# A change to a kernel

A Trainium2 kernel in raw Bass for eight cores. Each change is traced through the code before it is run; then its result is given, and at the end why.

## The inputs

From the reference program:

~~~python
kernel_name = 'mk_prb_d1_jaxref_4096_d99dc6'
def setup_inputs(seed: int = 0):
    np.random.seed(seed)
    _w = jnp.asarray
    def _L0_attn_setup():
        import jax, jax.numpy as jnp
        import numpy as np
        import math
        NUM_HEADS = 32
        HEAD_DIM = 128
        HIDDEN = NUM_HEADS * HEAD_DIM
        BATCH = 2
        SEQ = 2048
        def _alibi_slopes(n_heads):
            closest_pow2 = 2 ** math.floor(math.log2(n_heads))
            base = 2.0 ** (-2.0 ** (-(math.log2(closest_pow2) - 3)))
            slopes = [base ** i for i in range(1, closest_pow2 + 1)]
            if closest_pow2 != n_heads:
                extra_base = 2.0 ** (-2.0 ** (-(math.log2(2 * closest_pow2) - 3)))
                n_extra = min(closest_pow2, n_heads - closest_pow2)
                slopes += [extra_base ** i for i in range(1, 2 * n_extra + 1, 2)]
            return jnp.asarray(slopes, dtype=jnp.float32)
        key = jax.random.key(seed)
        k1, k2, k3, k4 = jax.random.split(key, 4)
        hidden_states = jax.random.normal(k1, (BATCH, SEQ, HIDDEN), dtype=jnp.float32)
        Wq = jax.random.normal(k2, (HIDDEN, HIDDEN), dtype=jnp.float32) * 0.02
        Wkv = jax.random.normal(k3, (HIDDEN, 2 * HEAD_DIM), dtype=jnp.float32) * 0.02
        Wo = jax.random.normal(k4, (HIDDEN, HIDDEN), dtype=jnp.float32) * 0.02
        return {'hidden_states': hidden_states, 'Wq': Wq, 'Wkv': Wkv, 'Wo': Wo}
    _L0_attn_in = _L0_attn_setup()
    def _L0_ffn_setup():
        import jax, jax.numpy as jnp
        import numpy as np
        BLOCK = 32
        key = jax.random.key(seed)
        k1, k2, k3 = jax.random.split(key, 3)
        B, S, I, O = (2, 2048, 4096, 4096)
        A = jax.random.normal(k1, (B, S, I), dtype=jnp.float32)
        w_q = jax.random.randint(k2, (O, I), 0, 255, dtype=jnp.int32)
        scales = jax.random.uniform(k3, (O, I // BLOCK), dtype=jnp.float32) * 0.05
        return {'A': A, 'w_q': w_q, 'scales': scales}
    _L0_ffn_in = _L0_ffn_setup()
    _d = {
        "L0_attn_hidden_states": _L0_attn_in["hidden_states"],
        "L0_attn_Wq": _L0_attn_in["Wq"],
        "L0_attn_Wkv": _L0_attn_in["Wkv"],
        "L0_attn_Wo": _L0_attn_in["Wo"],
        "L0_ffn_w_q": _L0_ffn_in["w_q"],
        "L0_ffn_scales": _L0_ffn_in["scales"],
    }
    _x0 = _d["L0_attn_hidden_states"]
    _d["L0_attn_hidden_states"] = jax.random.normal(jax.random.fold_in(jax.random.key(seed), 1), (4, 2048, 4096), dtype=_x0.dtype)
    del _x0
    return _d
~~~

## The kernel

This version passes the check below.

~~~python
import math
from contextlib import ExitStack
import numpy as np
import ml_dtypes
import concourse.bass as bass
import concourse.mybir as mybir
from concourse.bass_utils import run_bass_kernel_spmd
F32 = mybir.dt.float32
BF16 = mybir.dt.bfloat16
I32 = mybir.dt.int32
AF = mybir.ActivationFunctionType
ALU = mybir.AluOpType
B, S, D = 4, 2048, 4096
NH, HD = 32, 128
NT = 16
NOB = D // 128
ATT_SCALE = 1.0 / math.sqrt(HD)
BIG = 3.0e38
def _alibi_slopes(n_heads):
    cp2 = 2 ** math.floor(math.log2(n_heads))
    base = 2.0 ** (-2.0 ** (-(math.log2(cp2) - 3)))
    slopes = [base ** i for i in range(1, cp2 + 1)]
    if cp2 != n_heads:
        eb = 2.0 ** (-2.0 ** (-(math.log2(2 * cp2) - 3)))
        ne = min(cp2, n_heads - cp2)
        slopes += [eb ** i for i in range(1, 2 * ne + 1, 2)]
    return slopes
SLOPES = [float(s) for s in _alibi_slopes(NH)]
def pos_of(j):
    return 3 - j if j < 4 else j
def j_at(p):
    return 3 - p if p < 4 else p
def key_slot(t):
    return 2 * j_at(t) if t < 8 else 2 * (t - 8) + 1
def load_blocks(half):
    return [2 * j_at(p) + half for p in range(8)] + [2 * i + 1 - half for i in range(8)]
ORDER = [7, 0, 6, 1, 5, 2, 4, 3]
ITEMS = [(h, j) for h in range(NH) for j in ORDER]
NI = len(ITEMS)
LAG = 4
NORM = 2
def chunks_of(j):
    n = 256 * (j + 1)
    return [(0, n)] if n <= 1024 else [(0, 1024), (1024, n)]
def groups_of(j):
    n = 2 * j + 2
    return [(0, n)] if n <= 8 else [(0, n // 2), (n // 2, n)]
CH0, GR0 = [0], [0]
for _h, _j in ITEMS:
    CH0.append(CH0[-1] + len(chunks_of(_j)))
    GR0.append(GR0[-1] + len(groups_of(_j)))
NCH, NGR = CH0[NI], GR0[NI]
Q_FILL = {4: [(0, 0)], 6: [(1, 0)], 8: [(0, 1)], 9: [(1, 1)], 10: [(2, 0)], 11: [(2, 1)],
          12: [(3, 0)], 13: [(3, 1)], 15: [(4, 0)], 16: [(4, 1)]}
NH1 = 5
QG = []
for _t in range(NT + 1):
    QG += Q_FILL.get(_t, [])
NQ1 = len(QG)
QG += [(h, qc) for h in range(NH1, NH) for qc in range(2)]
QIDX = {g: i for i, g in enumerate(QG)}
PAIR = 9
QSTEPS = (len(QG) - NQ1) // 2 * PAIR
def q_done(h):
    return max(QIDX[(h, 0)], QIDX[(h, 1)]) + 1
def q_upto(g):
    if g < 0:
        return 0
    p, r = g // PAIR, g % PAIR + 1
    return min((len(QG) - NQ1) * 32, 64 * p + (r * 8 if r <= 4 else 32 + (r - 4) * 32 // 5))
FF0 = QSTEPS + 4
NSTEP = NI + LAG + 1
def f_upto(g):
    if g < NI:
        return max(0, (g + 1 - FF0) * 32 // (NI - FF0))
    return 32 + (g + 1 - NI) * 32 // (NSTEP - NI)
def build_rel(half):
    out = np.zeros((128, 2048), dtype=np.float64)
    qi = np.arange(128)[:, None]
    for s in range(16):
        off = (s // 2 * 2 + half if s % 2 == 0 else s // 2 * 2 + 1 - half) * 128
        k = off + np.arange(128)[None, :] - (14 + half) * 128 - qi
        out[:, s * 128:(s + 1) * 128] = np.where(k <= 0, k, -1e30)
    return out.astype(np.float32)
BASE = 16512
O_XNT = BASE
O_QAT = O_XNT + 65536
O_KT = O_QAT + 65536
O_VT = O_KT + 4096
O_WQ = O_VT + 4096
O_R = O_WQ + 16384
O_SB = O_R + 8192
O_PB = O_SB + 12288
O_PT = O_PB + 12288
O_SM = O_PT + 18432
def build_nc():
    nc = bass.Bass("TRN2", target_bir_lowering=False)
    x_d = nc.dram_tensor("x", [S, D], F32, kind="ExternalInput").ap()
    xT_d = nc.dram_tensor("xT", [D, 1024], F32, kind="ExternalInput").ap()
    wq_d = nc.dram_tensor("wq", [NH, 128, 32 * 128], F32, kind="ExternalInput").ap()
    wkv_d = nc.dram_tensor("wkv", [128, 32 * 256], F32, kind="ExternalInput").ap()
    wo_d = nc.dram_tensor("wo", [NOB, 128, 32 * 128], F32, kind="ExternalInput").ap()
    wqi_d = nc.dram_tensor("wqi", [NOB, 128, 32 * 128], I32, kind="ExternalInput").ap()
    scales_d = nc.dram_tensor("scales", [128, D], F32, kind="ExternalInput").ap()
    ident_d = nc.dram_tensor("ident", [128, 128], F32, kind="ExternalInput").ap()
    rel_d = nc.dram_tensor("rel", [128, 2048], F32, kind="ExternalInput").ap()
    out_d = nc.dram_tensor("out", [D, 1024], F32, kind="ExternalOutput").ap()
    at = nc.alloc_sbuf_tensor_at
    xnt = at("xnt", [128, 32 * 1024], BF16, offset=O_XNT)
    qat = at("qat", [128, NH * 1024], BF16, offset=O_QAT)
    kt = at("kt", [128, 2048], BF16, offset=O_KT)
    vt = at("vt", [128, 2048], BF16, offset=O_VT)
    wqs = at("wqs", [128, 2 * D], BF16, offset=O_WQ)
    xblk = at("xblk", [128, 3 * D], F32, offset=O_QAT + 8 * 2048)
    xn_tm = at("xn_tm", [128, 2 * D], BF16, offset=O_R)
    wkvb = at("wkvb", [128, 32 * 256], BF16, offset=O_R + 16384)
    xnto = at("xnto", [128, 2 * D], BF16, offset=O_R + 32768)
    knat = at("knat", [128, 2 * 128], BF16, offset=O_R + 49152)
    rel = at("rel_s", [128, 2048], F32, offset=O_R)
    sb = at("sb", [128, 3072], F32, offset=O_SB)
    pb = at("pb", [128, 2 * 2048 + 2 * 1024], BF16, offset=O_PB)
    pt = at("pt", [128, 18 * 512], BF16, offset=O_PT)
    wit = [at("wit0", [128, D], BF16, offset=O_WQ), at("wit1", [128, D], BF16, offset=O_R),
           at("wit2", [128, D], BF16, offset=O_PB)]
    wot = [at("wot0", [128, D], BF16, offset=O_WQ + 8192), at("wot1", [128, D], BF16, offset=O_SB),
           at("wot2", [128, D], BF16, offset=O_PT), at("wot3", [128, D], BF16, offset=O_PT + 8192)]
    xo = [at("xo0", [128, 1024], F32, offset=O_SB + 8192), at("xo1", [128, 1024], F32, offset=O_PB + 8192),
          at("xo2", [128, 1024], F32, offset=O_KT)]
    ident = at("ident_s", [128, 128], BF16, offset=O_SM)
    sct = at("sct", [128, 3 * 128], F32, offset=O_SM + 256)
    lnst = at("lnst", [128, 2 * 48], F32, offset=O_SM + 1792)
    lnag = at("lnag", [128, 2 * 2], F32, offset=O_SM + 2176)
    lnmv = at("lnmv", [128, 2 * 4], F32, offset=O_SM + 2208)
    mx = at("mx", [128, 4 * 2], F32, offset=O_SM + 2240)
    sm = at("sm", [128, 4], F32, offset=O_SM + 2272)
    rc = at("rc", [128, 4], F32, offset=O_SM + 2304)
    with ExitStack() as stk:
        sem = lambda name: stk.enter_context(nc.semaphore(name))
        ld = [sem(f"ld{i}") for i in range(3)]
        ident_ld = sem("ident_ld")
        wkv_ld = sem("wkv_ld")
        rel_ld = sem("rel_ld")
        sc_ld = [sem(f"sc_ld{i}") for i in range(3)]
        wq_ld = [sem(f"wq_ld{i}") for i in range(2)]
        wo_ld = [sem(f"wo_ld{i}") for i in range(4)]
        wi_ld = [sem(f"wi_ld{i}") for i in range(3)]
        xt_ld = [sem(f"xt_ld{i}") for i in range(3)]
        so = [sem(f"so{i}") for i in range(3)]
        ln_step = sem("ln_step")
        ln_var = sem("ln_var")
        ln_std = sem("ln_std")
        ln_ok = sem("ln_ok")
        xn_ok = sem("xn_ok")
        tr_ok = sem("tr_ok")
        xe_ok = sem("xe_ok")
        kv_ok = sem("kv_ok")
        ke_ok = sem("ke_ok")
        kt_ok = sem("kt_ok")
        kte_ok = sem("kte_ok")
        q_ok = sem("q_ok")
        qa_ok = sem("qa_ok")
        qv_ok = sem("qv_ok")
        sc_ok = sem("sc_ok")
        mx_ok = sem("mx_ok")
        ex_ok = sem("ex_ok")
        rc_ok = sem("rc_ok")
        pn_ok = sem("pn_ok")
        pt_ok = sem("pt_ok")
        pe_ok = sem("pe_ok")
        av_ok = sem("av_ok")
        ao_ok = sem("ao_ok")
        d0_ok = sem("d0_ok")
        dq_ok = sem("dq_ok")
        of_ok = sem("of_ok")
        oo_ok = sem("oo_ok")
        cmb_ok = sem("cmb_ok")
        st1 = ExitStack()
        en = st1.enter_context
        psKV = en(nc.psum_tensor("psKV", [128, 1024], F32))
        psKT = en(nc.psum_tensor("psKT", [128, 1024], BF16))
        en(nc.psum_tensor("ps_pad", [128, 512], F32))
        psT = en(nc.psum_tensor("psT", [128, 2048], BF16))
        psV = en(nc.psum_tensor("psV", [128, 512], F32))
        psQ = en(nc.psum_tensor("psQ", [128, 512], F32))
        st1.close()
        st2 = ExitStack()
        psS = st2.enter_context(nc.psum_tensor("psS", [128, 2048], F32))
        st2.close()
        st3 = ExitStack()
        psE = st3.enter_context(nc.psum_tensor("psE", [128, 4096], F32))
        st3.close()
        def q_bank(i):
            return psV if i < NQ1 and i % 2 == 1 else psQ
        def p_slice(g, n):
            p0 = g // 2 % 2 * 2048 if g % 2 == 0 else 4096 + g // 2 % 2 * 1024
            return pb[:, p0:p0 + n]
        def s_slice(g, a, b):
            s0 = 0 if g % 2 == 0 else 2048
            return sb[:, s0 + a:s0 + b]
        def e_bank(ob, half):
            bank = ((7, 1), (2, 3))[ob % 2][half]
            return psE[:, bank * 512:(bank + 1) * 512]
        def sync_program(e):
            for t in range(NT):
                if t >= 3:
                    e.wait_ge(xn_ok, t - 2)
                s = 2 - t % 3
                e.dma_start(out=xblk[:, s * D:(s + 1) * D], in_=x_d[t * 128:(t + 1) * 128, :]).then_inc(ld[t % 3], 16)
            for ob in range(3):
                e.dma_start(out=sct[:, ob * 128:(ob + 1) * 128],
                            in_=scales_d[:, ob * 128:(ob + 1) * 128]).then_inc(sc_ld[ob], 16)
            e.wait_ge(tr_ok, 4 * 15)
            e.dma_start(out=rel[:], in_=rel_d).then_inc(rel_ld, 16)
            for ob in range(NOB + 1):
                if ob < NOB:
                    if ob >= 3:
                        e.wait_ge(so[ob % 3], 16 * (ob // 3))
                    if ob == 0:
                        e.wait_ge(ex_ok, NI)
                    if ob == 1:
                        e.wait_ge(pt_ok, NGR)
                    if ob == 2:
                        e.wait_ge(sc_ok, NCH)
                    e.dma_start(out=xo[ob % 3][:], in_=xT_d[ob * 128:(ob + 1) * 128, :]).then_inc(xt_ld[ob % 3], 16)
                    if ob + 3 < NOB:
                        if ob == 0:
                            e.wait_ge(d0_ok, 4)
                        else:
                            e.wait_ge(dq_ok, ob)
                        e.dma_start(out=sct[:, (ob % 3) * 128:(ob % 3 + 1) * 128],
                                    in_=scales_d[:, (ob + 3) * 128:(ob + 4) * 128]).then_inc(sc_ld[ob % 3], 16)
                if ob >= 1:
                    o = ob - 1
                    e.wait_ge(cmb_ok, 2 * (o + 1))
                    e.dma_start(out=out_d[o * 128:(o + 1) * 128, :], in_=xo[o % 3][:]).then_inc(so[o % 3], 16)
            for i in range(3):
                e.wait_ge(so[i], 16 * ((NOB - i + 2) // 3))
        def gpsimd_program(e):
            e.dma_start(out=ident[:], in_=ident_d).then_inc(ident_ld, 16)
            e.wait_ge(ld[0], 16)
            e.dma_start(out=wkvb[:], in_=wkv_d).then_inc(wkv_ld, 16)
            e.wait_ge(ld[2], 16)
            for h in range(NH):
                if h >= 2:
                    e.wait_ge(q_ok, q_done(h - 2))
                e.dma_start(out=wqs[:, (h % 2) * D:(h % 2 + 1) * D], in_=wq_d[h]).then_inc(wq_ld[h % 2], 16)
            e.wait_ge(q_ok, q_done(NH - 2))
            e.dma_start(out=wit[0][:], in_=wqi_d[0]).then_inc(wi_ld[0], 16)
            e.wait_ge(q_ok, q_done(NH - 1))
            e.dma_start(out=wot[0][:], in_=wo_d[0]).then_inc(wo_ld[0], 16)
            e.wait_ge(mx_ok, NCH)
            e.dma_start(out=wit[1][:], in_=wqi_d[1]).then_inc(wi_ld[1], 16)
            e.wait_ge(ex_ok, NI)
            e.dma_start(out=wot[1][:], in_=wo_d[1]).then_inc(wo_ld[1], 16)
            e.wait_ge(pt_ok, NGR)
            e.dma_start(out=wit[2][:], in_=wqi_d[2]).then_inc(wi_ld[2], 16)
            e.wait_ge(av_ok, 2 * NH)
            for ob in range(2, 4):
                e.dma_start(out=wot[ob][:], in_=wo_d[ob]).then_inc(wo_ld[ob], 16)
            for ob in range(3, NOB):
                e.wait_ge(of_ok, ob - 2)
                e.dma_start(out=wit[ob % 3][:], in_=wqi_d[ob]).then_inc(wi_ld[ob % 3], 16)
                if ob + 1 < NOB:
                    e.wait_ge(oo_ok, ob - 2)
                    e.dma_start(out=wot[(ob + 1) % 4][:], in_=wo_d[ob + 1]).then_inc(wo_ld[(ob + 1) % 4], 16)
        def vector_program(e):
            def ln_stats(t):
                s, b2 = 2 - t % 3, t % 2
                e.wait_ge(ld[t % 3], 16 * (t // 3 + 1))
                for c in range(8):
                    ins = e.bn_stats(lnst[:, b2 * 48 + c * 6:b2 * 48 + (c + 1) * 6],
                                     xblk[:, s * D + c * 512:s * D + (c + 1) * 512])
                ins.then_inc(ln_step, 1)
                e.wait_ge(ln_step, 3 * t + 1)
                if t >= 2:
                    e.wait_ge(xn_ok, t - 1)
                e.bn_aggr(lnag[:, b2 * 2:(b2 + 1) * 2], lnst[:, b2 * 48:(b2 + 1) * 48]).then_inc(ln_step, 1)
                e.wait_ge(ln_step, 3 * t + 2)
                e.tensor_scalar(lnmv[:, b2 * 4:b2 * 4 + 1], lnag[:, b2 * 2 + 1:b2 * 2 + 2],
                                1e-5, None, ALU.add).then_inc(ln_var, 1)
                e.wait_ge(ln_std, t + 1)
                e.reciprocal(lnmv[:, b2 * 4 + 2:b2 * 4 + 3], lnmv[:, b2 * 4 + 1:b2 * 4 + 2]).then_inc(ln_step, 1)
                e.wait_ge(ln_step, 3 * t + 3)
                e.scalar_tensor_tensor(lnmv[:, b2 * 4 + 3:b2 * 4 + 4], lnag[:, b2 * 2:b2 * 2 + 1], -1.0,
                                       lnmv[:, b2 * 4 + 2:b2 * 4 + 3], ALU.mult, ALU.mult).then_inc(ln_ok, 1)
            def kv_evict(t):
                e.wait_ge(kv_ok, t + 1)
                if t >= 2:
                    e.wait_ge(kt_ok, t - 1)
                k0 = t % 2 * 512
                s = key_slot(t)
                e.tensor_copy(knat[:, t % 2 * 128:(t % 2 + 1) * 128], psKV[:, k0:k0 + 128])
                e.tensor_copy(vt[:, s * 128:(s + 1) * 128], psKV[:, k0 + 128:k0 + 256]).then_inc(ke_ok, 1)
            def kt_evict(t):
                s = key_slot(t)
                e.wait_ge(kt_ok, t + 1)
                e.tensor_copy(kt[:, s * 128:(s + 1) * 128], psKT[:, t % 2 * 128:(t % 2 + 1) * 128]).then_inc(kte_ok, 1)
            ln_stats(0)
            for t in range(NT + 1):
                if t + 1 < NT:
                    ln_stats(t + 1)
                if t >= 2:
                    kt_evict(t - 2)
                if t >= 1:
                    kv_evict(t - 1)
            kt_evict(NT - 1)
            def q_evict(i):
                h, qc = QG[i]
                e.wait_ge(q_ok, i + 1)
                e.tensor_scalar(qat[:, h * 1024 + qc * 512:h * 1024 + (qc + 1) * 512], psQ[:],
                                ATT_SCALE / SLOPES[h], None, ALU.mult).then_inc(qv_ok, 1)
            def row_min(g, k):
                h, j = ITEMS[g]
                c = CH0[g] + k
                a, b = chunks_of(j)[k]
                n = 256 * (j + 1)
                e.wait_ge(sc_ok, c + 1)
                if k == 0 and g >= 2:
                    e.wait_ge(ex_ok, g - 1)
                if c == 0:
                    e.wait_ge(rel_ld, 16)
                if k == 1:
                    e.wait_ge(mx_ok, c)
                prev = BIG if k == 0 else mx[:, g % 4 * 2:g % 4 * 2 + 1]
                e.tensor_tensor_reduce(s_slice(g, a, b), psS[:, c % 2 * 1024:c % 2 * 1024 + b - a],
                                       rel[:, 2048 - n + a:2048 - n + b], -SLOPES[h], prev, ALU.add, ALU.min,
                                       mx[:, g % 4 * 2 + k:g % 4 * 2 + k + 1]).then_inc(mx_ok, 1)
            def row_reciprocal(g):
                e.wait_ge(ex_ok, g + 1)
                e.reciprocal(rc[:, g % 4:g % 4 + 1], sm[:, g % 4:g % 4 + 1]).then_inc(rc_ok, 1)
            def normalise(g):
                n = 256 * (ITEMS[g][1] + 1)
                e.wait_ge(rc_ok, g + 1)
                e.tensor_scalar(p_slice(g, n), p_slice(g, n), rc[:, g % 4:g % 4 + 1], None,
                                ALU.mult).then_inc(pn_ok, 1)
            def av_evict(i):
                h, lo = i // 2, i % 2
                q0 = h * 1024 + (0 if lo else 512)
                e.wait_ge(av_ok, i + 1)
                e.tensor_copy(qat[:, q0:q0 + 512], psV[:]).then_inc(ao_ok, 1)
            def dequant_part(k):
                e.wait_ge(wi_ld[0], 16)
                e.wait_ge(sc_ld[0], 16)
                w = wit[0][:, k * 1024:(k + 1) * 1024].rearrange("p (t c) -> p t c", c=128)
                sc = bass.AP(sct, 0, [[3 * 128, 128], [0, 8], [1, 128]])
                e.scalar_tensor_tensor(w, w, 128.0, sc, ALU.subtract, ALU.mult).then_inc(d0_ok, 1)
            for g in range(NSTEP):
                for i in range(NQ1, len(QG)):
                    if q_upto(g - 2) < (i - NQ1 + 1) * 32 <= q_upto(g - 1):
                        q_evict(i)
                if g < NI:
                    row_min(g, 0)
                if NORM <= g < NI + NORM:
                    row_reciprocal(g - NORM)
                if g < NI and len(chunks_of(ITEMS[g][1])) == 2:
                    row_min(g, 1)
                if NORM <= g < NI + NORM:
                    normalise(g - NORM)
                if g >= 8 and g % 8 == LAG - 1:
                    av_evict(2 * (g // 8 - 1))
                if g >= 8 and g % 8 == LAG:
                    av_evict(2 * (g // 8 - 1) + 1)
                if QSTEPS <= g < QSTEPS + 4:
                    dequant_part(g - QSTEPS)
            def dequant(ob):
                b3 = ob % 3
                e.wait_ge(wi_ld[b3], 16 * (ob // 3 + 1))
                e.wait_ge(sc_ld[b3], 16 * (ob // 3 + 1))
                w = wit[b3][:].rearrange("p (t c) -> p t c", c=128)
                sc = bass.AP(sct, b3 * 128, [[3 * 128, 128], [0, 32], [1, 128]])
                e.scalar_tensor_tensor(w, w, 128.0, sc, ALU.subtract, ALU.mult).then_inc(dq_ok, 1)
            def combine(ob, half):
                xt = xo[ob % 3][:, half * 512:(half + 1) * 512]
                if ob == 0:
                    e.wait_ge(oo_ok, 1)
                else:
                    e.wait_ge(of_ok, ob + 1)
                e.wait_ge(xt_ld[ob % 3], 16 * (ob // 3 + 1))
                e.tensor_tensor(xt, e_bank(ob, half), xt, ALU.add).then_inc(cmb_ok, 1)
            dequant(1)
            for ob in range(NOB):
                if ob + 2 < NOB:
                    dequant(ob + 2)
                combine(ob, 0)
                combine(ob, 1)
        def scalar_program(e):
            def std(t):
                b2 = t % 2
                e.wait_ge(ln_var, t + 1)
                e.activation(lnmv[:, b2 * 4 + 1:b2 * 4 + 2], lnmv[:, b2 * 4:b2 * 4 + 1], AF.Sqrt).then_inc(ln_std, 1)
            def normed(t):
                s, b2 = 2 - t % 3, t % 2
                e.wait_ge(ln_ok, t + 1)
                if t >= 2:
                    e.wait_ge(tr_ok, 4 * (t - 1))
                e.activation(xn_tm[:, b2 * D:(b2 + 1) * D], xblk[:, s * D:(s + 1) * D], AF.Identity,
                             bias=lnmv[:, b2 * 4 + 3:b2 * 4 + 4], scale=lnmv[:, b2 * 4 + 2:b2 * 4 + 3]
                             ).then_inc(xn_ok, 1)
            def q_evict(h, qc):
                i = QIDX[(h, qc)]
                e.wait_ge(q_ok, i + 1)
                e.mul(qat[:, h * 1024 + qc * 512:h * 1024 + (qc + 1) * 512], q_bank(i)[:],
                      ATT_SCALE / SLOPES[h]).then_inc(qa_ok, 1)
            std(0)
            normed(0)
            for t in range(NT + 1):
                if t < NT:
                    if t >= 10:
                        e.wait_ge(kv_ok, t - 1)
                    for gr in range(4):
                        if gr == 3 and t + 1 < NT:
                            std(t + 1)
                        e.wait_ge(tr_ok, t * 4 + gr + 1)
                        if t < 8:
                            dst = bass.AP(xnt, (gr * 8) * 1024 + t * 128, [[32 * 1024, 128], [1024, 8], [1, 128]])
                        else:
                            dst = bass.AP(xnto, t % 2 * D + gr * 1024, [[2 * D, 128], [128, 8], [1, 128]])
                        e.copy(dst, psT[:, gr % 2 * 1024:(gr % 2 + 1) * 1024].rearrange("p (i c) -> p i c", c=128)
                               ).then_inc(xe_ok, 1)
                    if t + 1 < NT:
                        normed(t + 1)
                for h, qc in Q_FILL.get(t, []):
                    q_evict(h, qc)
            def exps(g):
                h, j = ITEMS[g]
                n = 256 * (j + 1)
                k = len(chunks_of(j)) - 1
                e.wait_ge(mx_ok, CH0[g + 1])
                if g >= 4:
                    e.wait_ge(pt_ok, GR0[g - 3])
                e.activation(p_slice(g, n), s_slice(g, 0, n), AF.Exp, bias=mx[:, g % 4 * 2 + k:g % 4 * 2 + k + 1],
                             scale=-1.0, accum_out=sm[:, g % 4:g % 4 + 1]).then_inc(ex_ok, 1)
            def pt_evict(g, k):
                h, j = ITEMS[g]
                i = GR0[g] + k
                a, b = groups_of(j)[k]
                e.wait_ge(pt_ok, i + 1)
                if k == 0 and g % 8 < 2 and h >= 1:
                    e.wait_ge(av_ok, 2 * (h - 1) + 1 + g % 8)
                c0 = a * 512 + (j - 4) * 128 if j >= 4 else (18 - b) * 512 + (3 - j) * 128
                e.copy(bass.AP(pt, c0, [[18 * 512, 128], [512, b - a], [1, 128]]),
                       psT[:, i % 2 * 1024:i % 2 * 1024 + (b - a) * 128].rearrange("p (i c) -> p i c", c=128)
                       ).then_inc(pe_ok, 1)
            for g in range(NI + LAG):
                if g >= LAG:
                    for k in range(len(groups_of(ITEMS[g - LAG][1]))):
                        pt_evict(g - LAG, k)
                if g < NI:
                    exps(g)
        def tensor_program(e):
            def q_matmul(i, dt):
                h, qc = QG[i]
                if dt == 0:
                    e.wait_ge(wq_ld[h % 2], 16 * (h // 2 + 1))
                    if NQ1 > i >= 2:
                        e.wait_ge(qa_ok, i - 1)
                    if i >= NQ1:
                        e.wait_ge(qa_ok, NQ1)
                    if i > NQ1:
                        e.wait_ge(qv_ok, i - NQ1)
                w0 = h % 2 * D + dt * 128
                ins = e.matmul(q_bank(i)[:], wqs[:, w0:w0 + 128],
                               xnt[:, dt * 1024 + qc * 512:dt * 1024 + (qc + 1) * 512],
                               start=(dt == 0), stop=(dt == 31))
                if dt == 31:
                    ins.then_inc(q_ok, 1)
            def x_transposes(t, gr):
                gid = t * 4 + gr
                if gr == 0:
                    e.wait_ge(xn_ok, t + 1)
                if gid == 0:
                    e.wait_ge(ident_ld, 16)
                if gid >= 2:
                    e.wait_ge(xe_ok, gid - 1)
                for i in range(8):
                    x0 = t % 2 * D + (gr * 8 + i) * 128
                    ins = e.transpose(psT[:, gid % 2 * 1024 + i * 128:gid % 2 * 1024 + (i + 1) * 128],
                                      xn_tm[:, x0:x0 + 128], ident[:])
                ins.then_inc(tr_ok, 1)
            def k_transpose(t):
                e.wait_ge(ke_ok, t + 1)
                if t >= 2:
                    e.wait_ge(kte_ok, t - 1)
                e.transpose(psKT[:, t % 2 * 128:(t % 2 + 1) * 128], knat[:, t % 2 * 128:(t % 2 + 1) * 128],
                            ident[:]).then_inc(kt_ok, 1)
            def kv_product(t, d0, d1):
                if d0 == 0:
                    e.wait_ge(xe_ok, 4 * (t + 1))
                    if t == 0:
                        e.wait_ge(wkv_ld, 16)
                    if t >= 2:
                        e.wait_ge(ke_ok, t - 1)
                for dt in range(d0, d1):
                    if t < 8:
                        lhsT = xnt[:, dt * 1024 + t * 128:dt * 1024 + (t + 1) * 128]
                    else:
                        lhsT = xnto[:, t % 2 * D + dt * 128:t % 2 * D + (dt + 1) * 128]
                    ins = e.matmul(psKV[:, t % 2 * 512:t % 2 * 512 + 256], lhsT, wkvb[:, dt * 256:(dt + 1) * 256],
                                   start=(dt == 0), stop=(dt == 31))
                if d1 == 32:
                    ins.then_inc(kv_ok, 1)
            for t in range(NT + 1):
                if t < NT:
                    x_transposes(t, 0)
                    x_transposes(t, 1)
                if t >= 2:
                    k_transpose(t - 2)
                if t >= 1:
                    kv_product(t - 1, 0, 10)
                if t < NT:
                    x_transposes(t, 2)
                if t >= 1:
                    kv_product(t - 1, 10, 20)
                if t < NT:
                    x_transposes(t, 3)
                if t >= 1:
                    kv_product(t - 1, 20, 32)
                for h, qc in Q_FILL.get(t, []):
                    for dt in range(32):
                        if t == NT and dt == 20:
                            k_transpose(NT - 1)
                        q_matmul(QIDX[(h, qc)], dt)
            def scores(g):
                h, j = ITEMS[g]
                p0 = h * 1024 + pos_of(j) * 128
                if g % 8 == 0 and h < NH1:
                    e.wait_ge(qa_ok, q_done(h))
                if g % 8 == 0 and h >= NH1:
                    e.wait_ge(qv_ok, q_done(h) - NQ1)
                if g == 0:
                    e.wait_ge(kte_ok, NT)
                for k, (a, b) in enumerate(chunks_of(j)):
                    c = CH0[g] + k
                    if c >= 2:
                        e.wait_ge(mx_ok, c - 1)
                    for k0 in range(a, b, 512):
                        k1 = min(b, k0 + 512)
                        ins = e.matmul(psS[:, c % 2 * 1024 + k0 - a:c % 2 * 1024 + k1 - a], qat[:, p0:p0 + 128],
                                       kt[:, k0:k1], start=True, stop=True)
                    ins.then_inc(sc_ok, 1)
            def p_transposes(g):
                h, j = ITEMS[g]
                n = 256 * (j + 1)
                e.wait_ge(pn_ok, g + 1)
                for k, (a, b) in enumerate(groups_of(j)):
                    gid = GR0[g] + k
                    if gid >= 2:
                        e.wait_ge(pe_ok, gid - 1)
                    for i in range(b - a):
                        kb = a + i if j >= 4 else b - 1 - i
                        ins = e.transpose(psT[:, gid % 2 * 1024 + i * 128:gid % 2 * 1024 + (i + 1) * 128],
                                          p_slice(g, n)[:, kb * 128:(kb + 1) * 128], ident[:])
                    ins.then_inc(pt_ok, 1)
            def by_v(i):
                h, lo = i // 2, i % 2
                e.wait_ge(pe_ok, GR0[8 * h + 7 + lo])
                if i >= 1:
                    e.wait_ge(ao_ok, i)
                nkb = 8 if lo else 16
                for kb in range(nkb):
                    if lo:
                        w = (4 - kb // 2) * 128
                        rhs, o0 = pt[:, (17 - kb) * 512:(17 - kb) * 512 + w], 0
                    else:
                        o0 = max(0, kb // 2 - 4) * 128
                        rhs, w = pt[:, kb * 512 + o0:(kb + 1) * 512], 512 - o0
                    ins = e.matmul(psV[:, o0:o0 + w], vt[:, kb * 128:(kb + 1) * 128], rhs,
                                   start=(kb == 0), stop=(kb == nkb - 1))
                ins.then_inc(av_ok, 1)
            def f_matmul(ob, dt, half, first, final):
                return e.matmul(e_bank(ob, half), wit[ob % 3][:, dt * 128:(dt + 1) * 128],
                                xnt[:, dt * 1024 + half * 512:dt * 1024 + (half + 1) * 512], start=first, stop=final)
            for g in range(NSTEP):
                if g < NI:
                    scores(g)
                if g >= 8 and g % 8 == LAG - 1:
                    by_v(2 * (g // 8 - 1))
                if g >= 8 and g % 8 == LAG:
                    by_v(2 * (g // 8 - 1) + 1)
                if LAG <= g < NI + LAG:
                    p_transposes(g - LAG)
                for m in range(q_upto(g - 1) if g else 0, q_upto(g)):
                    q_matmul(NQ1 + m // 32, m % 32)
                for m in range(f_upto(g - 1), f_upto(g)):
                    if m == 0:
                        e.wait_ge(d0_ok, 4)
                        e.wait_ge(qv_ok, len(QG) - NQ1)
                    if m == 32:
                        e.wait_ge(mx_ok, NCH)
                    ins = f_matmul(0, m % 32, m // 32, m % 32 == 0, False)
                    if m == 63:
                        ins.then_inc(of_ok, 1)
            for ob in range(NOB):
                e.wait_ge(wo_ld[ob % 4], 16 * (ob // 4 + 1))
                if ob == 0:
                    e.wait_ge(ao_ok, 2 * NH)
                if ob == 1:
                    e.wait_ge(mx_ok, NCH)
                if ob >= 2:
                    e.wait_ge(cmb_ok, 2 * (ob - 1))
                for h in range(NH):
                    for half in range(2):
                        ins = e.matmul(e_bank(ob, half), wot[ob % 4][:, h * 128:(h + 1) * 128],
                                       qat[:, h * 1024 + half * 512:h * 1024 + (half + 1) * 512],
                                       start=(ob > 0 and h == 0), stop=(ob == 0 and h == NH - 1))
                ins.then_inc(oo_ok, 1)
                if ob == 0:
                    continue
                e.wait_ge(dq_ok, ob)
                for dt in range(32):
                    for half in range(2):
                        ins = f_matmul(ob, dt, half, False, dt == 31)
                ins.then_inc(of_ok, 1)
        with nc.Block() as block:
            block.sync(sync_program)
            block.gpsimd(gpsimd_program)
            block.vector(vector_program)
            block.scalar(scalar_program)
            block.tensor(tensor_program)
    mybir.codegen_inst_isa_subclasses(nc)
    return nc
def _feature_order():
    return np.arange(D).reshape(128, 32).T.reshape(-1)
def _tiled(w, cols):
    runs = w.shape[1] // cols
    return np.ascontiguousarray(w.reshape(128, 32, runs, cols).transpose(2, 0, 1, 3)).reshape(runs, 128, 32 * cols)
def kernel(L0_attn_hidden_states, L0_attn_Wq, L0_attn_Wkv, L0_attn_Wo,
           L0_ffn_w_q, L0_ffn_scales):
    x = np.asarray(L0_attn_hidden_states, dtype=np.float32)
    wq = _tiled(np.asarray(L0_attn_Wq, dtype=np.float32), 128)
    wkv = _tiled(np.asarray(L0_attn_Wkv, dtype=np.float32), 256)[0]
    wo = np.asarray(L0_attn_Wo, dtype=np.float32)
    wo = np.ascontiguousarray(wo.reshape(NH, 128, NOB, 128).transpose(2, 1, 0, 3)).reshape(NOB, 128, NH * 128)
    wqi = _tiled(np.asarray(L0_ffn_w_q, dtype=np.int32).T, 128)
    scales = np.ascontiguousarray(np.asarray(L0_ffn_scales, dtype=np.float32).T)
    nc = build_nc()
    in_maps = []
    for c in range(8):
        b, half = c // 2, c % 2
        perm = np.concatenate([np.arange(t * 128, (t + 1) * 128) for t in load_blocks(half)])
        in_maps.append({
            "x": np.ascontiguousarray(x[b][perm][:, _feature_order()]),
            "xT": np.ascontiguousarray(x[b][perm[:1024]].T),
            "wq": wq, "wkv": wkv, "wo": wo, "wqi": wqi, "scales": scales,
            "ident": np.eye(128, dtype=np.float32),
            "rel": build_rel(half),
        })
    res = run_bass_kernel_spmd(nc, in_maps, core_ids=list(range(8)))
    out = np.empty((B, S, D), dtype=np.float32)
    for c in range(8):
        b, half = c // 2, c % 2
        oc = np.asarray(res.results[c]["out"], dtype=np.float32)
        for i, t in enumerate(load_blocks(half)[:8]):
            out[b, t * 128:(t + 1) * 128, :] = oc[:, i * 128:(i + 1) * 128].T
    return out
~~~

## The check

Each version is built for the chip and then run in the instruction-level simulator with its race detector on. The run must end, and the outputs must be finite and agree with the reference within bounds. A version can fail by a data race, a semaphore race, a deadlock, NaN or inf, wrong values, a read of memory that it has not written, or a refusal by the build. The simulator fills memory that was never written with NaN and refuses most reads of bytes that still belong to an earlier tile.

## Change 1, to the kernel above

~~~diff
--- before.py
+++ after.py
@@ -50,8 +50,8 @@
     CH0.append(CH0[-1] + len(chunks_of(_j)))
     GR0.append(GR0[-1] + len(groups_of(_j)))
 NCH, NGR = CH0[NI], GR0[NI]
-Q_FILL = {4: [(0, 0)], 6: [(1, 0)], 8: [(0, 1)], 9: [(1, 1)], 10: [(2, 0)], 11: [(2, 1)],
-          12: [(3, 0)], 13: [(3, 1)], 15: [(4, 0)], 16: [(4, 1)]}
+Q_FILL = {4: [(0, 0)], 5: [(1, 0)], 8: [(0, 1)], 9: [(1, 1)], 10: [(2, 0)], 11: [(2, 1)],
+          12: [(3, 0)], 13: [(3, 1)], 14: [(4, 0)], 16: [(4, 1)]}
 NH1 = 5
 QG = []
 for _t in range(NT + 1):
@@ -61,6 +61,8 @@
 QIDX = {g: i for i, g in enumerate(QG)}
 PAIR = 9
 QSTEPS = (len(QG) - NQ1) // 2 * PAIR
+def q_tile(h):
+    return max(t for t in Q_FILL for f, _ in Q_FILL[t] if f == h)
 def q_done(h):
     return max(QIDX[(h, 0)], QIDX[(h, 1)]) + 1
 def q_upto(g):
@@ -237,13 +239,31 @@
                 e.wait_ge(so[i], 16 * ((NOB - i + 2) // 3))
         def gpsimd_program(e):
             e.dma_start(out=ident[:], in_=ident_d).then_inc(ident_ld, 16)
-            e.wait_ge(ld[0], 16)
-            e.dma_start(out=wkvb[:], in_=wkv_d).then_inc(wkv_ld, 16)
-            e.wait_ge(ld[2], 16)
-            for h in range(NH):
+            def wq_load(h):
                 if h >= 2:
                     e.wait_ge(q_ok, q_done(h - 2))
                 e.dma_start(out=wqs[:, (h % 2) * D:(h % 2 + 1) * D], in_=wq_d[h]).then_inc(wq_ld[h % 2], 16)
+            def normed(t):
+                s, b2 = 2 - t % 3, t % 2
+                e.wait_ge(ln_ok, t + 1)
+                if t >= 2:
+                    e.wait_ge(tr_ok, 4 * (t - 1))
+                e.tensor_scalar(xn_tm[:, b2 * D:(b2 + 1) * D], xblk[:, s * D:(s + 1) * D],
+                                lnmv[:, b2 * 4 + 2:b2 * 4 + 3], lnmv[:, b2 * 4 + 3:b2 * 4 + 4], ALU.mult, ALU.add
+                                ).then_inc(xn_ok, 1)
+            e.wait_ge(ld[0], 16)
+            e.dma_start(out=wkvb[:], in_=wkv_d).then_inc(wkv_ld, 16)
+            for t in range(NT):
+                normed(t)
+                if t == 2:
+                    wq_load(0)
+                    wq_load(1)
+                for h in range(2, NH1 + 2):
+                    if q_tile(h - 2) + 1 == t:
+                        wq_load(h)
+            for h in range(2, NH):
+                if h >= NH1 + 2 or q_tile(h - 2) + 1 >= NT:
+                    wq_load(h)
             e.wait_ge(q_ok, q_done(NH - 2))
             e.dma_start(out=wit[0][:], in_=wqi_d[0]).then_inc(wi_ld[0], 16)
             e.wait_ge(q_ok, q_done(NH - 1))
@@ -388,27 +408,18 @@
                 b2 = t % 2
                 e.wait_ge(ln_var, t + 1)
                 e.activation(lnmv[:, b2 * 4 + 1:b2 * 4 + 2], lnmv[:, b2 * 4:b2 * 4 + 1], AF.Sqrt).then_inc(ln_std, 1)
-            def normed(t):
-                s, b2 = 2 - t % 3, t % 2
-                e.wait_ge(ln_ok, t + 1)
-                if t >= 2:
-                    e.wait_ge(tr_ok, 4 * (t - 1))
-                e.activation(xn_tm[:, b2 * D:(b2 + 1) * D], xblk[:, s * D:(s + 1) * D], AF.Identity,
-                             bias=lnmv[:, b2 * 4 + 3:b2 * 4 + 4], scale=lnmv[:, b2 * 4 + 2:b2 * 4 + 3]
-                             ).then_inc(xn_ok, 1)
             def q_evict(h, qc):
                 i = QIDX[(h, qc)]
                 e.wait_ge(q_ok, i + 1)
                 e.mul(qat[:, h * 1024 + qc * 512:h * 1024 + (qc + 1) * 512], q_bank(i)[:],
                       ATT_SCALE / SLOPES[h]).then_inc(qa_ok, 1)
             std(0)
-            normed(0)
             for t in range(NT + 1):
                 if t < NT:
                     if t >= 10:
                         e.wait_ge(kv_ok, t - 1)
                     for gr in range(4):
-                        if gr == 3 and t + 1 < NT:
+                        if gr == 2 and t + 1 < NT:
                             std(t + 1)
                         e.wait_ge(tr_ok, t * 4 + gr + 1)
                         if t < 8:
@@ -417,8 +428,6 @@
                             dst = bass.AP(xnto, t % 2 * D + gr * 1024, [[2 * D, 128], [128, 8], [1, 128]])
                         e.copy(dst, psT[:, gr % 2 * 1024:(gr % 2 + 1) * 1024].rearrange("p (i c) -> p i c", c=128)
                                ).then_inc(xe_ok, 1)
-                    if t + 1 < NT:
-                        normed(t + 1)
                 for h, qc in Q_FILL.get(t, []):
                     q_evict(h, qc)
             def exps(g):
~~~

### Trace

1. Hunks in order.
 - `Q_FILL`: head 1's first half moves from t=6 to t=5, and head 4's first half from t=15 to t=14. This touches `psQ`/`psV`, `q_ok`, `qa_ok` and `wq_ld`.
 - `q_tile(h)` is new: the last t at which head h is projected in stage one.
 - `gpsimd_program`: `wq_load` is factored out and `wait_ge(ld[2], 16)` goes. `normed(t)` arrives as a `tensor_scalar` reading `xblk` and `lnmv`, writing `xn_tm` and incrementing `xn_ok`. The weight loads interleave with it.
 - `scalar_program`: `normed` and its calls go, and `std(t + 1)` moves from gr==3 to gr==2.

2. Projection order. Flattening `Q_FILL` over t gives (0,0),(1,0),(0,1),(1,1),(2,0),(2,1),(3,0),(3,1),(4,0),(4,1), the same sequence, so `NQ1`=10 and every `QIDX` stand. Are the tiles present at the new times? (1,0) at t=5 reads `xnt` columns 0..511, which are tiles 0..3. The tensor queue has already passed `wait_ge(xe_ok, 4 * (t + 1))` in `kv_product(4)`, a value of 20, so tiles 0..4 are copied. (4,0) at t=14 reads the same columns. Both closed.

3. Banks for the moved projections. Index 1 uses `psV`, which nothing used earlier. Index 8 uses `psQ` after `wait_ge(qa_ok, 7)`, so index 6's eviction is done. Tensor and scalar both use `Q_FILL.get(t, [])`, so the eviction order matches. The k_transpose of tile 15 sits under `t == NT and dt == 20`; t=16 still has exactly one entry, so it fires once.

4. The new operand. `e.tensor_scalar(xn_tm.., xblk.., lnmv[..+2], lnmv[..+3], ALU.mult, ALU.add)` has all operands in SBUF, so the Trainium skill's ban on GpSimd access to PSUM is not met. Both scalars are [128,1] fp32, one dtype. The positions agree with the kernel's other calls, such as `1e-5, None, ALU.add`. The value is x*rstd + (-mean*rstd): column 2 is `reciprocal` of the std and column 3 is mean*(-1)*rstd. This matches the removed Identity with scale column 2 and bias column 3. The output is bf16 as before.

5. Are the scalars written before the Pool engine reads them? Column 2 is written by `reciprocal`, incrementing `ln_step`; vector then waits `ln_step` 3t+3 and writes column 3 with `ln_ok`. `wait_ge(ln_ok, t + 1)` therefore covers both columns. It also covers the data in `xblk`, since vector waited `ld` before bn_stats.

6. Reuse of `lnmv` and `lnag`. For t>=2 vector waits `xn_ok, t - 1` before bn_aggr, so normed(t-2) has finished with that slot before columns 0..3 are rewritten. Scalar's `std(t)` writes column 1 only after `ln_var` t+1, which comes later still.

7. Reuse of `xblk`. Sync waits `xn_ok, t - 2` before loading tile t: for t=3 the value is 1, meaning normed(0) completed; for t=15 it is 13, meaning normed(12). The slot is `2 - t % 3`, so the previous user is exactly t-3. bn_stats of that tile precedes its `ln_ok`. Closed.

8. Reuse of `xn_tm`. normed(2) waits `tr_ok` 4, tile 0 fully transposed; normed(15) waits 56, tiles 0..13. Tensor reads after `xn_ok, t + 1`. `rel` covers `O_R`..+8192, slot 0 only; its load waits `tr_ok` 60, after tile 14, the last user of slot 0. `sb` covers slot 1, but it is first written after `sc_ok`, and scores follow every x_transposes on the tensor queue.

9. Does another engine now write memory that used to be protected by scalar's program order? Scalar's copies of tile t formerly preceded `xn_ok` t+2. Consumers of the copies wait explicitly: `xe_ok, gid - 1` guards the `psT` halves, one 2048-byte bank each, and `xe_ok, 4*(t+1)` guards the products. `xnto` reuse is guarded by scalar's own `kv_ok, t - 1` from t=10; copies for 8 and 9 are first uses. Nothing depends on the lost order. `xblk` overlaps `qat` from head 8 on; head 8 is written by vector after a `q_ok` whose tensor queue passed `xn_ok` 16, so every Pool read is over.

10. Weight loads. `q_tile` gives 8, 9, 11, 13 and 16 for heads 0..4. So load 2 follows normed(9), load 3 normed(10), load 4 normed(12), load 5 normed(14). Head 6 has 17 >= 16 and goes to the tail loop. There `h >= NH1 + 2` is tested first, so `q_tile` is never called for an absent head. The tail yields 6, 7, ..., 31, each head once and ascending. Each load waits `q_done(h - 2)`, guarding the half of `wqs`, and keeps `wq_ld[h % 2]` increments ordered after waits on the previous value.

11. Can those inline waits form a cycle? Load 2 waits `q_ok` 3, produced at tensor t=8. That iteration needs `xn_ok` 9, given by normed(8), and `wq_ld[0]` 16, issued after normed(2). Scalar at t=8 needs `std(9)`, hence vector's ln_stats(9), needing `xn_ok` 8 and a tile load needing `xn_ok` 7. None needs normed(10), which stands behind the load. Load 3 waits 4 (t=9), after normed(10). Load 4 waits 6 (t=11), after normed(12). Load 5 waits 8 (t=13), after normed(14). In each case the producing iteration t'-1 needs at most normed(t'-1), already issued. Consumers: head 2 at t=10, head 3 at 12, head 4 at 14 have their loads issued earlier without needing those iterations.

12. `std(t + 1)` before copy gr 2. Tensor needs that copy only for the next tile's first group and for the products of tile t. `ln_var` t+2 needs vector to have finished loop t-1: kv_evict(t-2) and kt_evict(t-3), both produced in tensor iteration t-1. That iteration's last groups need copies of tile t-1, already made by scalar. It also needs `xn_ok` t, normed(t-1). For t=0, scalar copies groups 0 and 1, then runs std(1), fed by ln_stats(1), which has no xn wait. For t=14, std(15) needs `xn_ok` 14, normed(13), ahead of load 5. For t=15 no std is issued. No cycle.

13. The start of the Pool queue. `wait_ge(ld[0], 16)` is met only by tile 0: tile 3's load on the same semaphore needs `xn_ok` 1, now issued after that wait. The dropped `ld[2]` wait guarded no bytes, since `wqs` has no alias in use that early.

14. Pool neighbours. Successive normed calls use different `xn_tm` halves, and no Pool instruction reads another's output, so the Trainium skill's GPSIMD warning that consecutive Pool instructions are no barrier between cores does not bite. Pool and Vector may contend for the shared SBUF port pair; that costs time only.

15. Weighing. No fault was found. The riskiest new access is the Pool engine's write of `xn_tm` against the tensor engine's reads; `wait_ge(tr_ok, 4 * (t - 1))` closes it, and the inline `wq_load` waits always look back to iterations whose inputs were already issued. The forecast is a pass.

Verdict before the run: it passes the check (chance of passing: 91 in 100).

### Result

The version passed the check. It also gave the right result on a Trainium2 chip.

## Why change 1 passed

A near version deadlocked:

~~~text
DeadlockException: Deadlock detected!
simulate(): machine quiescent with 5 timeline(s) still parked — deadlock:
  Core 0: DVE is stuck at I-573 (EventSemaphore, just before kernel.py:302): ln_std (Sem126) is 1 and must be >= 2. Everything found on this core that adds to it has run; ACT I-3634 (Activation, kernel.py:410) is the last in program order.
  Core 0: SP is stuck at I-83 (EventSemaphore, just before kernel.py:210): xn_ok (Sem128) is 1 and must be >= 2. PL I-309 (TensorScalarPtr, kernel.py:251) would add 1, but comes 1 instruction after I-308, where PL is stuck; 14 more instructions would add to it.
[cut]
~~~

From that version to this one:

~~~diff
--- before.py
+++ after.py
@@ -420,4 +420,6 @@
                         e.wait_ge(kv_ok, t - 1)
                     for gr in range(4):
+                        if gr == 2 and t + 1 < NT:
+                            std(t + 1)
                         e.wait_ge(tr_ok, t * 4 + gr + 1)
                         if t < 8:
~~~

The riskiest place is the normalisation, now a chain across three engines. Vector's `ln_stats(t)` parks at `e.wait_ge(ln_std, t + 1)` until scalar takes a square root, and Pool's `normed` waits on the `ln_ok` that follows. In this version scalar calls `std(t + 1)` at `gr == 2`, before copying groups 2 and 3 of tile t. That is safe: before vector gives that `ln_var` it needs the load of tile t+1, the evictions that tensor iteration t-1 feeds, and `xn_ok` t, and all of these need at most `normed(t - 1)`. No inline `wq_load` stands ahead of a `normed` that its own `q_ok` wait needs: load 5, for instance, comes after `normed(14)` and waits for `q_ok` 8 from iteration 13.

The near version lacks exactly the two lines of the hunk, so only `std(0)` remains. The message agrees: `ln_std` is 1, must be at least 2, and everything found that adds to it has run. Vector stops in `ln_stats(1)`. Pool is stuck at I-308, likely on `ln_ok` 2, since I-309 is the `tensor_scalar` just after it. SP therefore waits for `xn_ok` 2 before loading tile 4. The rule comes from code and message: a wait needs an increment that some engine still issues.

The trace in hindsight. The forecast was right. Step 12 decided it, by following `std(t + 1)` back to evictions and `normed(t - 1)`; step 11 did the same for the inline loads, with `q_ok` values 3, 4, 6 and 8. The pass settles the doubt about a cycle between Pool's weight loads and its normalising, and the chip run shows that the Pool `tensor_scalar` with two [128,1] scalars works there.

To carry over. When a block that one engine ran is split so that another engine does part of it, check that each semaphore in the chain still gets the increments per trip that its waits count on, and that no inline wait on the new engine stands ahead of work its own producer needs.
